# A change to a kernel

A Trainium2 kernel in Tile for eight cores. Each change is traced through the code before it is run; then its result is given, and at the end why.

## The inputs

From the reference program:

~~~python
kernel_name = 'mk_decoder_preln_d1_seqx_r8_6a9439'
~~~

The reference program's inputs, by name, type and shape, before any split over the cores:

~~~text
x: bfloat16 [4, 256, 128]
ctx_1024: bfloat16 [4, 64, 128]
L0_attn_w_qkv: bfloat16 [128, 384]
L0_attn_ln_w: bfloat16 [128]
L0_attn_w_proj: bfloat16 [128, 128]
L0_xattn_ln_gamma: bfloat16 [128]
L0_xattn_ln_beta: bfloat16 [128]
L0_xattn_w_q: bfloat16 [128, 1024]
L0_xattn_w_kv: bfloat16 [128, 2048]
L0_xattn_w_out: bfloat16 [1024, 128]
L0_xattn_b_out: bfloat16 [128]
L0_xattn_gate: bfloat16 [1]
L0_ffn_router_w: bfloat16 [16, 128]
L0_ffn_bias: bfloat16 [16]
L0_ffn_gate_w: bfloat16 [16, 128, 128]
L0_ffn_up_w: bfloat16 [16, 128, 128]
L0_ffn_down_w: bfloat16 [16, 128, 128]
L0_ffn_sh_gate_w: bfloat16 [128, 256]
L0_ffn_sh_up_w: bfloat16 [128, 256]
L0_ffn_sh_down_w: bfloat16 [256, 128]
~~~

## The kernel

This version passes the check below.

~~~python
import ml_dtypes
import numpy as np
import concourse.bass as bass
import concourse.tile as tile
from concourse import mybir
DP = ("core_a", "core_b", "hbm")
F32 = mybir.dt.float32
F32R = mybir.dt.float32r
F16 = mybir.dt.float16
BF = mybir.dt.bfloat16
I32 = mybir.dt.int32
ALU = mybir.AluOpType
ACT = mybir.ActivationFunctionType
AX = mybir.AxisListType
def input_shard_spec():
    return {
        "x": (("core_a", "core_b"), "hbm", None),
        "ctx_1024": (("core_a", "core_b"), None, None),
    }
def _consts():
    p = np.arange(128)
    mask_t = np.where((p[:, None] % 32) > np.arange(32)[None, :], -1e30, 0.0)
    mask_s = np.where(np.arange(32)[None, :] > (p[:, None] % 32), -1e30, 0.0)
    ones_bd = (p[:, None] // 32 == (np.arange(128)[None, :] // 8) % 4).astype(np.float64)
    blk2 = (p[:, None] // 64 == np.arange(2)[None, :]).astype(np.float64)
    c = np.concatenate([mask_t, mask_s, ones_bd, blk2], axis=1)
    return np.ascontiguousarray(c.astype(ml_dtypes.bfloat16))
def kernel(tc: tile.TileContext, ins: dict, outs: list) -> None:
    nc = tc.nc
    sp = nc.sync
    P = 128
    cst = nc.inline_tensor(_consts(), name="kconsts")
    low = nc.inline_tensor(
        np.ascontiguousarray(np.broadcast_to(np.r_[-2.0 - np.arange(16) * 2.0**-19, 3e38], (128, 17)).astype(np.float32)), name="klow"
    )
    with tc.sbuf_pool(name="sb", bufs=1) as sb, tc.psum_pool(name="ps", bufs=1) as ps:
        def st(shape, dt, name):
            return sb.tile(list(shape), dt, name=name)
        def bank(i, shape, dt, name):
            return ps.tile(list(shape), dt, name=name, tag="b%d" % i)
        mine = st([P, 128], BF, "mine")
        every = [st([64, 8, 128], BF, "every%d" % h) for h in range(2)]
        ET = mybir.EngineType
        with tc.manual_schedule(engines={ET.PE, ET.DVE, ET.Activation, ET.Pool, ET.SP}):
            _body(tc, nc, ins, st, bank, cst, low, mine)
        out = outs[0][:, :, :].flatten_outer_dims().rearrange("(p h i) f -> h p i f", h=2, i=8)
        with tc.collective(replica_groups=[list(range(8))], shared_outs=[t[:] for t in every], sems=2) as cc:
            for h in range(2):
                cc.remote_dma_broadcast_einops(
                    every[h][:], mine[64 * h:64 * h + 64, :], remote_sem=cc.sems[h], repeat="R (q i) f -> S (R q) i f", sizes={"i": 8}
                )
            for h in range(2):
                cc.wait_inc(cc.sems[h], 16, acquire=[every[h][:]])
        for h, eng in enumerate((nc.sync, nc.scalar)):
            eng.dma_start(out=out[h], in_=every[h][:])
def _body(tc, nc, ins, st, bank, cst, low, mine):
    P = 128
    pe, act, dve, pool, sp = nc.tensor, nc.scalar, nc.vector, nc.gpsimd, nc.sync
    x_sb = st([P, 128], BF, "x_sb")
    wqkv = st([P, 384], BF, "wqkv")
    ctx = st([64, 128], BF, "ctx")
    cs_t = st([P, 194], BF, "cs_t")
    lnw = st([P, 128], BF, "lnw")
    wkv = st([P, 2048], BF, "wkv")
    wq2 = st([P, 1024], BF, "wq2")
    wp = st([P, 128], BF, "wp")
    wo2 = st([P, 8, 128], BF, "wo2")
    gb = st([P, 2], BF, "gb")
    gate = st([P, 1], BF, "gate")
    bo = st([1, 128], BF, "bo")
    rw = st([16, 128], BF, "rw")
    rbias = st([P, 16], BF, "rbias")
    masked = st([P, 17], F32, "masked")
    gw = st([P, 18, 128], BF, "gw")
    uw = st([P, 18, 128], BF, "uw")
    dw = st([P, 18, 128], BF, "dw")
    sp.dma_start(out=x_sb[:], in_=ins["x"][:, :, :].flatten_outer_dims())
    act.dma_start(out=wqkv[:], in_=ins["L0_attn_w_qkv"][:, :])
    sp.dma_start(out=ctx[:], in_=ins["ctx_1024"][:, :, :].flatten_outer_dims())
    act.dma_start(out=lnw[:], in_=ins["L0_attn_ln_w"][:].unsqueeze(0).broadcast_to([P, 128]))
    sp.dma_start(out=cs_t[:], in_=cst[:, :])
    sp.dma_start(out=wkv[:], in_=ins["L0_xattn_w_kv"][:, :])
    sp.dma_start(out=wq2[:], in_=ins["L0_xattn_w_q"][:, :])
    sp.dma_start(out=wp[:], in_=ins["L0_attn_w_proj"][:, :])
    sp.dma_start(out=wo2[:], in_=ins["L0_xattn_w_out"][:, :].rearrange("(j p) n -> p j n", p=128))
    sp.dma_start(out=gw[:, 16:18, :], in_=ins["L0_ffn_sh_gate_w"][:, :].rearrange("d (s f) -> d s f", s=2))
    sp.dma_start(out=uw[:, 16:18, :], in_=ins["L0_ffn_sh_up_w"][:, :].rearrange("d (s f) -> d s f", s=2))
    sp.dma_start(out=gw[:, 0:16, :], in_=ins["L0_ffn_gate_w"][:, :, :].rearrange("e d f -> d e f"))
    sp.dma_start(out=uw[:, 0:16, :], in_=ins["L0_ffn_up_w"][:, :, :].rearrange("e d f -> d e f"))
    sp.dma_start(out=dw[:, 16:18, :], in_=ins["L0_ffn_sh_down_w"][:, :].rearrange("(s f) d -> f s d", s=2))
    sp.dma_start(out=dw[:, 0:16, :], in_=ins["L0_ffn_down_w"][:, :, :].rearrange("e f d -> f e d"))
    ident_t = st([P, 128], BF, "ident")
    id16_t = st([P, 128], F16, "id16")
    onesf = st([P, 128], BF, "onesf")
    kh = st([P, 4, 136], F16, "kh")
    kl = st([P, 4, 136], F16, "kl")
    vh = st([P, 128], F16, "vh")
    vl = st([P, 128], F16, "vl")
    sel = st([P, 4, 4, 32], F16, "sel")
    qh = st([P, 4, 160], F16, "qh")
    ql = st([P, 4, 160], F16, "ql")
    dve.memset(onesf[:], 1.0)
    pool.affine_select(
        out=ident_t[:], in_=onesf[:], pattern=[[-1, 128]], compare_op=ALU.is_equal, fill=0.0, base=0, channel_multiplier=1
    )
    pool.tensor_copy(id16_t[:], ident_t[:])
    perm = st([P, 128], BF, "perm")
    pool.tensor_copy(
        perm[:].rearrange("p (h q i) -> p q h i", h=2, q=8), ident_t[:].rearrange("p (q h i) -> p q h i", h=2, q=8)
    )
    ident, id16, ones = ident_t[:], id16_t[:], onesf[:]
    c5 = st([P, 4], F32, "c5")
    dve.memset(c5[:, 1:2], 1e-10)
    dve.memset(c5[:, 2:3], -0.5)
    for t in (kh, qh, kl, ql):
        dve.memset(t[:].rearrange("p a x -> p (a x)").bitcast(F32), 0.0)
    dve.tensor_copy(sel[:], id16_t[:].rearrange("p (g k) -> p g k", k=32).unsqueeze(2).broadcast_to([P, 4, 4, 32]))
    pool.dma_start(out=gb[:, 0:1], in_=ins["L0_xattn_ln_gamma"][:].unsqueeze(1))
    pool.dma_start(out=gb[:, 1:2], in_=ins["L0_xattn_ln_beta"][:].unsqueeze(1))
    pool.dma_start(out=gate[:], in_=ins["L0_xattn_gate"][:].unsqueeze(0).broadcast_to([P, 1]))
    w2 = st([P, 128], F32, "w2")
    pool.tensor_tensor(out=w2[:], in0=lnw[:], in1=lnw[:], op=ALU.mult)
    pool.dma_start(out=bo[:], in_=ins["L0_xattn_b_out"][:].unsqueeze(0))
    pool.dma_start(out=rw[:], in_=ins["L0_ffn_router_w"][:, :])
    pool.dma_start(out=rbias[:], in_=ins["L0_ffn_bias"][:].unsqueeze(0).broadcast_to([P, 16]))
    pool.dma_start(out=masked[:], in_=low[:, :])
    mask_t = cs_t[:, 0:32]
    mask_s = cs_t[:, 32:64]
    ones_bd = cs_t[:, 64:192]
    blk2 = cs_t[:, 192:194]
    act.preload_act_table_set("natural_log_exp_and_others")
    def kview(t):
        return t[:, :, 0:128].rearrange("p a (r e) -> p a r e", e=32)[:, :, :, 0:8]
    def qview(t):
        return t[:, :, 0:32]
    def kflat(t, a):
        return t[:].rearrange("p a x -> p (a x)")[:, a * 128:(a + 1) * 128]
    x1t = bank(5, [P, 128], F32, "x1")
    x1 = x1t[:]
    fill_rhs = ones.unsqueeze(1).broadcast_to([P, 2, 128])
    wcount = [0]
    def warm(n, b):
        t = bank(b, [P, 256], F32, "warm%d" % wcount[0])
        wcount[0] += 1
        for k in range(n):
            pe.matmul(t[:], ones, fill_rhs, start=True, stop=True)
    warm(8, 7)
    xT_ps = bank(0, [P, 128], BF, "xT_ps")
    pe.transpose(xT_ps[:], x_sb[:], ident)
    xT = st([P, 128], BF, "xT")
    dve.tensor_copy(xT[:], xT_ps[:])
    warm(1, 7)
    cs_ps = bank(2, [P, 384], F32, "cs_ps")
    csb = st([P, 384], F32, "csb")
    qkv = bank(1, [P, 384], F32, "qkv")
    sl = [slice(128, 256), slice(0, 128), slice(256, 384)]
    for i in range(2):
        pe.matmul(cs_ps[:, sl[i]], ones, wqkv[:, sl[i]], start=True, stop=True)
    for i in range(3):
        pe.matmul(qkv[:, sl[i]], xT[:], wqkv[:, sl[i]], start=True, stop=True)
    cs2_ps = bank(4, [P, 128], F32, "cs2_ps")
    pe.matmul(cs2_ps[:], ones, wqkv[:, sl[2]], start=True, stop=True)
    act.copy(csb[:, sl[0]], cs_ps[:, sl[0]])
    act.copy(csb[:, sl[1]], cs_ps[:, sl[1]])
    act.copy(csb[:, sl[2]], cs2_ps[:])
    pe.matmul(x1, perm[:], x_sb[:], start=True, stop=False, skip_group_check=True)
    cT_ps = bank(6, [P, 64], BF, "cT_ps")
    pe.transpose(cT_ps[:], ctx[:], ident[0:64, 0:64])
    cT = st([P, 64], BF, "cT")
    ST = bank(3, [P, 512], F32, "ST")
    pe.matmul(ST[:], ident, mask_t.unsqueeze(1).broadcast_to([P, 16, 32]), start=True, stop=False)
    warm(4, 7)
    stt = st([P, 6], F32, "stt")
    mv = st([P, 2], F32, "mv")
    nmu = st([P, 1], F32, "nmu")
    epsp = st([P, 1], F32, "epsp")
    qk = st([P, 2, 128], F32, "qk")
    ss = st([P, 3], F32, "ss")
    junk = st([P, 2, 128], F32, "junk")
    dve.bn_stats(stt[:], x_sb[:])
    dve.bn_aggr(mv[:], stt[:])
    dve.tensor_scalar(out=nmu[:], in0=mv[:, 0:1], scalar1=-1.0, scalar2=None, op0=ALU.mult)
    dve.tensor_scalar(out=epsp[:], in0=mv[:, 1:2], scalar1=1e-5, scalar2=1e-6, op0=ALU.add, op1=ALU.mult)
    dve.tensor_scalar(out=ss[:, 2:3], in0=mv[:, 1:2], scalar1=1e-5, scalar2=128.0 * (1.0 - 1e-6), op0=ALU.add, op1=ALU.mult)
    dve.scalar_tensor_tensor(out=qk[:, 1, :], in0=csb[:, 128:256], scalar=nmu[:], in1=qkv[:, 128:256], op0=ALU.mult, op1=ALU.add)
    act.activation(out=junk[:, 1, :], in_=qk[:, 1, :], func=ACT.Square, accum_out=ss[:, 1:2])
    dve.scalar_tensor_tensor(out=qk[:, 0, :], in0=csb[:, 0:128], scalar=nmu[:], in1=qkv[:, 0:128], op0=ALU.mult, op1=ALU.add)
    dve.scalar_tensor_tensor(
        out=junk[:, 0, :], in0=qk[:, 0, :], scalar=1.0, in1=qk[:, 0, :], op0=ALU.mult, op1=ALU.mult, accum_out=ss[:, 0:1]
    )
    lns = st([P, 3], F32, "lns")
    rqk = st([P, 3], F32, "rqk")
    act.activation(out=lns[:], in_=ss[:], func=ACT.Ln, bias=epsp[:], scale=1.0 / 128)
    act.activation(out=rqk[:], in_=lns[:], func=ACT.Exp, scale=-0.5)
    kw = st([P, 128], F32, "kw")
    vc = st([P, 128], F32, "vc")
    dve.scalar_tensor_tensor(out=kw[:], in0=qk[:, 1, :], scalar=float(8.0**-0.5), in1=w2[:], op0=ALU.mult, op1=ALU.mult)
    dve.scalar_tensor_tensor(out=vc[:], in0=csb[:, 256:384], scalar=nmu[:], in1=qkv[:, 256:384], op0=ALU.mult, op1=ALU.add)
    kr = "p (r a d) -> p a r d"
    qr = "p (r e) -> p r e"
    kw_v = kw[:].rearrange(kr, r=4, a=4)
    q_v = qk[:, 0, :].rearrange(qr, r=4)
    dve.tensor_scalar(out=kview(kh), in0=kw_v, scalar1=rqk[:, 1:2], scalar2=None, op0=ALU.mult)
    act.activation(out=qview(qh), in_=q_v, func=ACT.Copy, scale=rqk[:, 0:1])
    kn = st([P, 128], F32, "kn")
    qn = st([P, 128], F32, "qn")
    act.activation(out=qn[:], in_=qk[:, 0, :], func=ACT.Copy, scale=rqk[:, 0:1])
    dve.tensor_scalar(out=kn[:], in0=kw[:], scalar1=rqk[:, 1:2], scalar2=None, op0=ALU.mult)
    dve.tensor_tensor(out=kview(kl), in0=kn[:].rearrange(kr, r=4, a=4), in1=kview(kh), op=ALU.subtract)
    pool.tensor_tensor(out=qview(ql), in0=qn[:].rearrange(qr, r=4), in1=qview(qh), op=ALU.subtract)
    act.activation(out=vh[:], in_=vc[:], func=ACT.Copy, scale=rqk[:, 2:3])
    def gv(t):
        return t[:].rearrange("p g (a k) -> p a g k", k=32)
    def pv(t, o):
        return t[:, o:o + 4, :].rearrange("p a (g k) -> p a g k", k=32)
    S = bank(1, [P, 512], F32, "S")
    thk_ps = bank(0, [P, 4, 128], F16, "thk_ps")
    thq_ps = bank(4, [P, 4, 128], F16, "thq_ps")
    tlk_ps = bank(2, [P, 4, 128], F16, "tlk_ps")
    kTh = st([P, 4, 128], F16, "kTh")
    qTh = st([P, 4, 128], F16, "qTh")
    kTl = st([P, 4, 128], F16, "kTl")
    qTl = st([P, 4, 128], F16, "qTl")
    pe.matmul(S[:], ident, mask_s.unsqueeze(1).broadcast_to([P, 16, 32]), start=True, stop=False)
    warm(3, 7)
    for t, src in ((thk_ps, kh), (thq_ps, qh), (tlk_ps, kl)):
        for a in range(4):
            pe.transpose(t[:, a, :], kflat(src, a), id16)
    dve.tensor_copy(cT[:], cT_ps[:])
    tlq_ps = bank(6, [P, 4, 128], F16, "tlq_ps")
    for a in range(4):
        pe.transpose(tlq_ps[:, a, :], kflat(ql, a), id16)
    dve.tensor_copy(gv(kTh), pv(thk_ps, 0))
    act.copy(gv(qTh)[:, 2:4], pv(thq_ps, 0)[:, 2:4])
    dve.tensor_copy(gv(qTh)[:, 0:2], pv(thq_ps, 0)[:, 0:2])
    dve.scalar_tensor_tensor(out=vl[:], in0=vc[:], scalar=rqk[:, 2:3], in1=vh[:], op0=ALU.mult, op1=ALU.subtract)
    act.copy(gv(kTl), pv(tlk_ps, 0))
    act.copy(gv(qTl), pv(tlq_ps, 0))
    k2_ps = bank(0, [P, 8, 64], F32, "k2_ps")
    for g in range(4):
        pe.matmul(S[:, 128 * g:128 * g + 128], qTh[:, g, :], kTh[:, g, :], start=False, stop=(g == 3))
    for g in range(4):
        pe.matmul(ST[:, 128 * g:128 * g + 128], kTh[:, g, :], qTh[:, g, :], start=False, stop=False)
    vbh = st([P, 4, 128], F16, "vbh")
    vbl = st([P, 4, 128], F16, "vbl")
    def vb_mm(src, dst):
        for g in range(4):
            pe.matmul(dst[:, g, :], sel[:, g, :, :].rearrange("p a k -> p (a k)"), src[:], start=True, stop=True)
    for kt, qt in ((kTl, qTh),):
        for g in range(4):
            pe.matmul(ST[:, 128 * g:128 * g + 128], kt[:, g, :], qt[:, g, :], start=False, stop=False)
    vbh_ps = bank(7, [P, 4, 128], F32, "vbh_ps")
    vb_mm(vh, vbh_ps)
    for j in range(8):
        pe.matmul(k2_ps[:, j, :], wkv[:, 128 * j:128 * j + 128], cT[:], start=True, stop=True)
    for kt, qt in ((kTh, qTl),):
        for g in range(4):
            pe.matmul(ST[:, 128 * g:128 * g + 128], kt[:, g, :], qt[:, g, :], start=False, stop=False)
    tg = st([P, 2], F32, "tg")
    bt = st([1, 128], F32R, "bt")
    one1 = st([1, 128], F32R, "one1")
    pool.tensor_copy(one1[:], onesf[0:1, :])
    nm = st([P, 16], BF, "nm")
    dve.tensor_reduce(nm[:], S[:].rearrange("p (g k) -> p g k", k=32), axis=AX.X, op=ALU.max, negate=True)
    k2 = st([P, 8, 64], F16, "k2")
    v2 = st([P, 8, 64], F16, "v2")
    act.activation(out=tg[:, 0:1], in_=gate[:], func=ACT.Exp, scale=2.0)
    act.activation(out=k2[:], in_=k2_ps[:], func=ACT.Copy, scale=0.125)
    for g in range(4):
        for a in range(4):
            i = 4 * g + a
            pe.matmul(
                ST[32 * a:32 * a + 32, 128 * g:128 * g + 128],
                nm[:, i:i + 1].broadcast_to([P, 32]),
                ident,
                start=False,
                stop=(g == 3),
            )
    vbl_ps = bank(2, [P, 4, 128], F32, "vbl_ps")
    vb_mm(vl, vbl_ps)
    v2_ps = bank(6, [P, 8, 64], F32, "v2_ps")
    for j in range(8):
        pe.matmul(v2_ps[:, j, :], wkv[:, 1024 + 128 * j:1024 + 128 * j + 128], cT[:], start=True, stop=True)
    PT = st([P, 4, 128], F16, "PT")
    act.activation(out=PT[:].rearrange("p g c -> p (g c)"), in_=ST[:], func=ACT.Exp)
    wqT_ps = bank(1, [P, 4, 128], BF, "wqT_ps")
    wqT2_ps = bank(3, [P, 4, 128], BF, "wqT2_ps")
    for j in range(4):
        pe.transpose(wqT_ps[:, j, :], wq2[:, 128 * j:128 * j + 128], ident)
    wqT = st([P, 8, 128], BF, "wqT")
    dve.tensor_tensor(out=vbh[:], in0=vbh_ps[:], in1=ones_bd.unsqueeze(1).broadcast_to([P, 4, 128]), op=ALU.mult)
    dve.tensor_tensor(out=vbl[:], in0=vbl_ps[:], in1=ones_bd.unsqueeze(1).broadcast_to([P, 4, 128]), op=ALU.mult)
    dve.tensor_scalar(out=tg[:, 0:1], in0=tg[:, 0:1], scalar1=1.0, scalar2=None, op0=ALU.add)
    dve.tensor_copy(wqT[:, 0:4, :], wqT_ps[:])
    dve.reciprocal(tg[:, 1:2], tg[:, 0:1])
    dve.tensor_scalar(out=tg[:, 0:1], in0=tg[:, 1:2], scalar1=-2.0, scalar2=1.0, op0=ALU.mult, op1=ALU.add)
    L_ps = bank(0, [P, 128], F32, "L_ps")
    for r in range(4):
        pe.matmul(
            L_ps[32 * r:32 * r + 32, :], ones_bd[:, 32 * r:32 * r + 32], PT[:, :, 32 * r:32 * r + 32], start=True, stop=True
        )
    rL = st([P, 128], F32, "rL")
    lnL = st([P, 128], F32, "lnL")
    act.activation(out=lnL[:], in_=L_ps[:], func=ACT.Ln)
    act.activation(out=rL[:], in_=lnL[:], func=ACT.Exp, scale=-1.0)
    act.copy(v2[:], v2_ps[:])
    yT = bank(4, [P, 128], F32, "yT")
    for g in range(4):
        for vb, first in ((vbh, True), (vbl, False)):
            for r in range(4):
                o = yT[32 * r:32 * r + 32, 32 * g:32 * g + 32]
                pe.matmul(o, vb[:, g, 32 * r:32 * r + 32], PT[:, g, 32 * r:32 * r + 32], start=first, stop=not first)
    for j in range(4):
        pe.transpose(wqT2_ps[:, j, :], wq2[:, 512 + 128 * j:640 + 128 * j], ident)
    wpr = st([P, 128], F32R, "wpr")
    pool.tensor_copy(wpr[:], wp[:])
    gbf = st([P, 2], F32, "gbf")
    pool.tensor_copy(gbf[:], gb[:])
    gs = st([P, 8], F32, "gs")
    pool.memset(gs[:, 4:8], -3e38)
    th1 = st([P, 17], F32, "th1")
    pool.memset(th1[:, 16:17], 2e-20)
    bias2 = st([P, 4, 2, 4], F32, "bias2")
    bias2v = bias2[:].rearrange("p g d e -> p g (d e)")
    for d in range(2):
        pool.tensor_scalar(
            out=bias2[:, :, d, :], in0=rbias[:].rearrange("p (g e) -> p g e", e=4), scalar1=2.0, scalar2=1.0, op0=ALU.mult, op1=ALU.add
        )
    yn = st([P, 128], F32R, "yn")
    q4 = "p (q h i) -> p q h i"
    dve.tensor_tensor(
        out=yn[:].rearrange("p (h q i) -> p q h i", h=2, q=8),
        in0=yT[:].rearrange(q4, h=2, q=8),
        in1=rL[:].rearrange(q4, h=2, q=8),
        op=ALU.mult,
    )
    dve.tensor_copy(wqT[:, 4:8, :], wqT2_ps[:])
    dve.tensor_scalar(out=bt[:], in0=bo[:], scalar1=tg[0:1, 0:1], scalar2=None, op0=ALU.mult)
    G = st([P, 2, 512], F16, "G")
    U = st([P, 2, 4, 128], F16, "U")
    gps = [bank(2, [P, 8, 64], F32, "gp0"), bank(0, [P, 8, 64], F32, "gp1")]
    for j in range(4):
        for par in range(2):
            pe.matmul(
                gps[par][:, j, :], wqT[64 * par:64 * par + 64, j, :], k2[64 * par:64 * par + 64, j, :], start=True, stop=True
            )
    pe.matmul(x1, yn[:], wpr[:], start=False, stop=True, skip_group_check=True)
    for j in range(4, 8):
        for par in range(2):
            pe.matmul(
                gps[par][:, j, :], wqT[64 * par:64 * par + 64, j, :], k2[64 * par:64 * par + 64, j, :], start=True, stop=True
            )
    act.copy(G[:, 0, :], gps[0][:].rearrange("p j k -> p (j k)"))
    def layer_stats(src, tag):
        s6 = st([P, 6], F32, "s6" + tag)
        m2 = st([P, 2], F32, "m2" + tag)
        dve.bn_stats(s6[:], src)
        dve.bn_aggr(m2[:], s6[:])
        return m2
    ups = [bank(6, [P, 4, 128], F32, "up0"), bank(7, [P, 4, 128], F32, "up1")]
    for par in range(2):
        for j in range(8):
            h2 = j % 2
            pe.matmul(
                ups[par][64 * h2:64 * h2 + 64, j // 2, :],
                v2[64 * par:64 * par + 64, j, :],
                wo2[64 * par:64 * par + 64, j, :],
                start=True,
                stop=True,
            )
    rwT_ps = bank(3, [P, 16], BF, "rwT_ps")
    pe.transpose(rwT_ps[:], rw[:], ident[0:16, 0:16])
    warm(8, 4)
    mv2 = layer_stats(x1, "b")
    ln2 = st([P, 1], F32, "ln2")
    rstd2 = st([P, 1], F32, "rstd2")
    act.activation(out=ln2[:], in_=mv2[:, 1:2], func=ACT.Ln, bias=c5[:, 1:2], scale=1.0 + 1e-5)
    act.activation(out=rstd2[:], in_=ln2[:], func=ACT.Exp, scale=-0.5)
    rwT = st([P, 16], BF, "rwT")
    act.activation(out=rwT[:], in_=rwT_ps[:], func=ACT.Copy, scale=0.5)
    act.copy(G[:, 1, :], gps[1][:].rearrange("p j k -> p (j k)"))
    act.activation(out=U[:, 0, :, :], in_=ups[0][:], func=ACT.Copy, scale=tg[:, 0:1])
    act.activation(out=U[:, 1, :, :], in_=ups[1][:], func=ACT.Copy, scale=tg[:, 0:1])
    xn2 = st([P, 128], F16, "xn2")
    dve.tensor_scalar(out=xn2[:], in0=x1, scalar1=mv2[:, 0:1], scalar2=rstd2[:], op0=ALU.subtract, op1=ALU.mult)
    xn2_ps = bank(3, [P, 128], F16, "xn2_ps")
    pe.transpose(xn2_ps[:], xn2[:], id16)
    xnT = st([P, 128], F16, "xnT")
    warm(3, 4)
    dve.tensor_scalar(out=xnT[:], in0=xn2_ps[:], scalar1=gbf[:, 0:1], scalar2=gbf[:, 1:2], op0=ALU.mult, op1=ALU.add)
    S2 = [bank(1, [P, 512], F32, "S2a"), bank(4, [P, 512], F32, "S2b")]
    ST2 = [bank(2, [P, 4, 128], F32, "ST2a"), bank(0, [P, 4, 128], F32, "ST2b")]
    for par in range(2):
        pe.matmul(S2[par][:], xnT[:], G[:, par, :], start=True, stop=True)
    for par in range(2):
        for jj in range(4):
            pe.matmul(ST2[par][:, jj, :], G[:, par, 128 * jj:128 * jj + 128], xnT[:], start=(jj == 0), stop=False)
    nm2 = st([P, 2, 8], BF, "nm2")
    PT2 = st([P, 2, 4, 128], F16, "PT2")
    rl = st([P, 16], F16, "rl")
    PN = st([P, 2, 4, 128], F16, "PN")
    l_ps = [None, None]
    rlB = [None, None]
    for par in range(2):
        dve.tensor_reduce(nm2[:, par, :], S2[par][:].rearrange("p (h k) -> p h k", k=64), axis=AX.X, op=ALU.max, negate=True)
        for j in range(8):
            h2 = j % 2
            pe.matmul(
                ST2[par][64 * h2:64 * h2 + 64, j // 2, :],
                nm2[:, par, j:j + 1].broadcast_to([P, 64]),
                ident,
                start=False,
                stop=(j >= 6),
            )
        act.activation(out=PT2[:, par, :, :], in_=ST2[par][:], func=ACT.Exp)
    act.preload_act_table_set("silu_and_others")
    def denominators_mm(par):
        l_ps[par] = bank(3 if par == 0 else 1, [P, 8], F32, "l_ps%d" % par)
        for jj in range(4):
            pe.matmul(l_ps[par][:, 2 * jj:2 * jj + 2], PT2[:, par, jj, :], blk2, start=True, stop=True)
    def recip(par):
        with nc.allow_low_precision(reason="fp16 softmax denominators"):
            dve.reciprocal(rl[:, 8 * par:8 * par + 8], l_ps[par][:])
    def spread(par):
        rlB[par] = bank(6 if par == 0 else 4, [P, 4, 128], F16, "rlB%d" % par)
        for j in range(8):
            h2 = j % 2
            pe.transpose(
                rlB[par][64 * h2:64 * h2 + 64, j // 2, :], rl[:, 8 * par + j:8 * par + j + 1].broadcast_to([P, 64]), id16
            )
    warm(1, 7)
    denominators_mm(0)
    recip(0)
    pe.matmul(x1, one1[:], bt[:], start=False, stop=False, skip_group_check=True)
    rs_ps = bank(1, [P, 16], F32, "rs_ps")
    pe.matmul(rs_ps[:], ones, rwT[:], start=True, stop=True)
    nrs = st([P, 16], F32, "nrs")
    dve.tensor_scalar(out=nrs[:], in0=rs_ps[:], scalar1=-1.0, scalar2=None, op0=ALU.mult)
    x1T_t = bank(2, [P, 128], F32, "x1T")
    x1T = x1T_t[:]
    pe.matmul(x1T, x_sb[:], perm[:], start=True, stop=False)
    pe.matmul(x1T, wpr[:], yn[:], start=False, stop=False)
    pe.matmul(x1T, bt[:], one1[:], start=False, stop=False)
    spread(0)
    denominators_mm(1)
    recip(1)
    dve.tensor_tensor(out=PN[:, 0, :, :], in0=rlB[0][:], in1=PT2[:, 0, :, :], op=ALU.mult)
    spread(1)
    dve.tensor_tensor(out=PN[:, 1, :, :], in0=rlB[1][:], in1=PT2[:, 1, :, :], op=ALU.mult)
    def u_mm(par, lo, hi):
        for jj in range(lo, hi):
            pe.matmul(x1, PN[:, par, jj, :], U[:, par, jj, :], start=False, stop=(par == 1 and jj == 3), skip_group_check=True)
    def uT_mm(par, lo, hi):
        for jj in range(lo, hi):
            pe.matmul(x1T, U[:, par, jj, :], PN[:, par, jj, :], start=False, stop=(par == 1 and jj == 3))
    u_mm(0, 0, 4)
    uT_mm(0, 0, 1)
    u_mm(1, 0, 4)
    uT_mm(0, 1, 4)
    uT_mm(1, 0, 4)
    s63 = st([P, 6], F32, "s6c")
    mv3 = st([P, 2], F32, "m2c")
    xh = st([P, 128], BF, "xh")
    xl = st([P, 128], BF, "xl")
    dve.bn_stats(s63[:], x1)
    act.copy(xh[:], x1T)
    dve.bn_aggr(mv3[:], s63[:])
    rstd3 = st([P, 1], F32, "rstd3")
    v3 = st([P, 1], F32, "v3")
    dve.tensor_scalar(out=v3[:], in0=mv3[:, 1:2], scalar1=1e-5, scalar2=None, op0=ALU.add)
    pool.tensor_tensor(out=rstd3[:], in0=v3[:], in1=c5[:, 2:3], op=ALU.pow)
    dve.tensor_tensor(out=xl[:], in0=x1T, in1=xh[:], op=ALU.subtract)
    warm(4, 7)
    lg = bank(4, [P, 16], F32, "lg")
    pe.matmul(lg[:], xh[:], rwT[:], start=True, stop=False)
    pe.matmul(lg[:], xl[:], rwT[:], start=False, stop=True)
    lgc = st([P, 16], F32, "lgc")
    dve.scalar_tensor_tensor(out=lgc[:], in0=nrs[:], scalar=mv3[:, 0:1], in1=lg[:], op0=ALU.mult, op1=ALU.add)
    th = st([P, 16], F32, "th")
    act.activation(out=th[:], in_=lgc[:], func=ACT.Tanh, scale=rstd3[:])
    hh = st([P, 128], BF, "hh")
    dve.tensor_scalar(out=hh[:], in0=x1, scalar1=mv3[:, 0:1], scalar2=rstd3[:], op0=ALU.subtract, op1=ALU.mult)
    warm(4, 7)
    hT_ps = bank(4, [P, 128], BF, "hT_ps")
    pe.transpose(hT_ps[:], hh[:], ident)
    hT = st([P, 128], BF, "hT")
    act.copy(hT[:], hT_ps[:])
    grp = [(16, 2), (0, 4), (4, 4), (8, 4), (12, 4)]
    GB = [3, 1, 2, 0, 2]
    UB = [3, 6, 7, 1, 3]
    gp_t, up_t, sg_t, a1_t, us_t, a2_t = [{} for _ in range(6)]
    def gateup(i):
        gate_mm(i)
        up_mm(i)
    def gate_mm(i):
        e0, n = grp[i]
        if i == 0:
            both = bank(3, [P, 4, 128], F32, "gups0")
            gp_t[0], up_t[0] = both[:, 0:2, :], both[:, 2:4, :]
        else:
            gp_t[i] = bank(GB[i], [P, n, 128], F32, "gps%d" % i)
        for k in range(n):
            pe.matmul(gp_t[i][:, k, :], gw[:, e0 + k, :], hT[:], start=True, stop=True)
    def up_mm(i):
        e0, n = grp[i]
        if i > 0:
            up_t[i] = bank(UB[i], [P, n, 128], F32, "ups%d" % i)
        for k in range(n):
            pe.matmul(up_t[i][:, k, :], uw[:, e0 + k, :], hT[:], start=True, stop=True)
    def silu(i):
        sg_t[i] = st([P, grp[i][1], 128], BF, "sg%d" % i)
        act.activation(out=sg_t[i][:], in_=gp_t[i][:], func=ACT.Silu)
    def up_copy(i):
        us_t[i] = st([P, grp[i][1], 128], BF, "us%d" % i)
        act.copy(us_t[i][:], up_t[i][:])
    def a1(i, eng):
        a1_t[i] = st([P, grp[i][1], 128], BF, "a1%d" % i)
        eng.tensor_tensor(out=a1_t[i][:], in0=us_t[i][:] if i in us_t else up_t[i][:], in1=sg_t[i][:], op=ALU.mult)
    gateup(0)
    silu(0)
    s2 = st([P, 4, 2, 4], F32, "s2")
    thv = th[:].rearrange("p (g e) -> p g e", e=4)
    dve.tensor_tensor(out=s2[:], in0=thv.unsqueeze(2).broadcast_to([P, 4, 2, 4]), in1=bias2[:], op=ALU.add)
    s2f = s2[:].rearrange("p g d e -> p g (d e)")
    pr = st([P, 4, 6], F32, "pr")
    dve.tensor_tensor(out=pr[:, :, 0:4], in0=s2f[:, :, 0:4], in1=s2f[:, :, 1:5], op=ALU.add)
    dve.tensor_tensor(out=pr[:, :, 4:6], in0=s2f[:, :, 0:2], in1=s2f[:, :, 2:4], op=ALU.add)
    dve.tensor_scalar(out=th1[:, 0:16], in0=th[:], scalar1=1.0, scalar2=None, op0=ALU.add)
    dve.tensor_reduce(gs[:, 0:4], pr[:], axis=AX.X, op=ALU.max)
    gateup(1)
    silu(1)
    gateup(2)
    silu(2)
    up_copy(2)
    a1(2, pool)
    t8 = st([P, 8], F32, "t8")
    dve.max(t8[:], gs[:])
    gm = st([P, 4], I32, "gm")
    dve.tensor_scalar(out=gm[:], in0=gs[:, 0:4], scalar1=t8[:, 1:2], scalar2=None, op0=ALU.is_ge)
    dve.copy_predicated(
        masked[:, 0:16].rearrange("p (g e) -> p g e", e=4), gm[:].unsqueeze(2).broadcast_to([P, 4, 4]), s2f[:, :, 0:4]
    )
    e8 = st([P, 8], F32, "e8")
    dve.max(e8[:], masked[:, 0:16])
    a1(0, dve)
    tw = st([P, 17], BF, "tw")
    tws = st([P, 1], F32, "tws")
    dve.scalar_tensor_tensor(out=tw[:], in0=masked[:], scalar=e8[:, 3:4], in1=th1[:], op0=ALU.is_ge, op1=ALU.mult, accum_out=tws[:])
    cB = [bank(4, [P, 8, 128], BF, "cBa"), None]
    def spread_cw(h):
        for e in range(8):
            pe.transpose(cB[h][:, e, :], tw[:, 8 * h + e:8 * h + e + 1].broadcast_to([P, 128]), ident)
    def down(i, src, acc, first, last):
        e0, n = grp[i]
        for k in range(n):
            pe.matmul(acc, src[:, k, :], dw[:, e0 + k, :], start=first and k == 0, stop=last and k == n - 1, skip_group_check=True)
    gate_mm(3)
    up_mm(3)
    silu(3)
    spread_cw(0)
    a1(1, dve)
    gate_mm(4)
    silu(4)
    down(0, a1_t[0], x1, False, True)
    x2s = st([P, 128], F32, "x2s")
    cB[1] = bank(6, [P, 8, 128], BF, "cBb")
    spread_cw(1)
    up_mm(4)
    up_copy(4)
    act.copy(x2s[:], x1)
    routed = bank(7, [P, 128], F32, "routed")
    def a2(i):
        a2_t[i] = st([P, 4, 128], BF, "a2%d" % i)
        o = 4 * ((i - 1) % 2)
        dve.tensor_tensor(out=a2_t[i][:], in0=cB[(i - 1) // 2][:, o:o + 4, :], in1=a1_t[i][:], op=ALU.mult)
    rtw = st([P, 1], F32, "rtw")
    dve.reciprocal(rtw[:], tws[:])
    dve.tensor_scalar(out=rtw[:], in0=rtw[:], scalar1=2.5, scalar2=None, op0=ALU.mult)
    a2(1)
    a1(3, dve)
    down(1, a2_t[1], routed[:], True, False)
    a2(2)
    down(2, a2_t[2], routed[:], False, False)
    a2(3)
    down(3, a2_t[3], routed[:], False, False)
    a1(4, dve)
    a2(4)
    down(4, a2_t[4], routed[:], False, True)
    dve.scalar_tensor_tensor(out=mine[:], in0=routed[:], scalar=rtw[:], in1=x2s[:], op0=ALU.mult, op1=ALU.add)
~~~

## The check

Each version is built for the chip and then run in the instruction-level simulator with its race detector on. The run must end, and the outputs must be finite and agree with the reference within bounds. A version can fail by a data race, a semaphore race, a deadlock, NaN or inf, wrong values, a read of memory that it has not written, or a refusal by the build. The simulator fills memory that was never written with NaN and refuses most reads of bytes that still belong to an earlier tile. Tile gives a tile its slot at its first write; tiles of one tag take their slots in the order in which the code first writes them, while other ready work may be reordered; a deadlock over slots is found when the kernel is built.

## Change 1, to the kernel above

~~~diff
--- before.py
+++ after.py
@@ -39,20 +39,15 @@
         def bank(i, shape, dt, name):
             return ps.tile(list(shape), dt, name=name, tag="b%d" % i)
         mine = st([P, 128], BF, "mine")
-        every = [st([64, 8, 128], BF, "every%d" % h) for h in range(2)]
+        every = st([P, 8, 128], BF, "every")
         ET = mybir.EngineType
         with tc.manual_schedule(engines={ET.PE, ET.DVE, ET.Activation, ET.Pool, ET.SP}):
             _body(tc, nc, ins, st, bank, cst, low, mine)
-        out = outs[0][:, :, :].flatten_outer_dims().rearrange("(p h i) f -> h p i f", h=2, i=8)
-        with tc.collective(replica_groups=[list(range(8))], shared_outs=[t[:] for t in every], sems=2) as cc:
-            for h in range(2):
-                cc.remote_dma_broadcast_einops(
-                    every[h][:], mine[64 * h:64 * h + 64, :], remote_sem=cc.sems[h], repeat="R (q i) f -> S (R q) i f", sizes={"i": 8}
-                )
-            for h in range(2):
-                cc.wait_inc(cc.sems[h], 16, acquire=[every[h][:]])
-        for h, eng in enumerate((nc.sync, nc.scalar)):
-            eng.dma_start(out=out[h], in_=every[h][:])
+        with tc.collective(replica_groups=[list(range(8))], shared_outs=[every[:]], sems=1) as cc:
+            (recv,) = cc.sems
+            cc.remote_dma_broadcast_einops(every[:], mine[:], remote_sem=recv, repeat="R (q i) f -> S (R q) i f", sizes={"i": 8})
+            cc.wait_inc(recv, 16, acquire=[every[:]])
+        sp.dma_start(out=outs[0][:, :, :].flatten_outer_dims().rearrange("(p i) f -> p i f", i=8), in_=every[:])
 def _body(tc, nc, ins, st, bank, cst, low, mine):
     P = 128
     pe, act, dve, pool, sp = nc.tensor, nc.scalar, nc.vector, nc.gpsimd, nc.sync
@@ -104,10 +99,6 @@
         out=ident_t[:], in_=onesf[:], pattern=[[-1, 128]], compare_op=ALU.is_equal, fill=0.0, base=0, channel_multiplier=1
     )
     pool.tensor_copy(id16_t[:], ident_t[:])
-    perm = st([P, 128], BF, "perm")
-    pool.tensor_copy(
-        perm[:].rearrange("p (h q i) -> p q h i", h=2, q=8), ident_t[:].rearrange("p (q h i) -> p q h i", h=2, q=8)
-    )
     ident, id16, ones = ident_t[:], id16_t[:], onesf[:]
     c5 = st([P, 4], F32, "c5")
     dve.memset(c5[:, 1:2], 1e-10)
@@ -163,7 +154,7 @@
     act.copy(csb[:, sl[0]], cs_ps[:, sl[0]])
     act.copy(csb[:, sl[1]], cs_ps[:, sl[1]])
     act.copy(csb[:, sl[2]], cs2_ps[:])
-    pe.matmul(x1, perm[:], x_sb[:], start=True, stop=False, skip_group_check=True)
+    pe.matmul(x1, ident, x_sb[:], start=True, stop=False, skip_group_check=True)
     cT_ps = bank(6, [P, 64], BF, "cT_ps")
     pe.transpose(cT_ps[:], ctx[:], ident[0:64, 0:64])
     cT = st([P, 64], BF, "cT")
@@ -218,7 +209,8 @@
     thq_ps = bank(4, [P, 4, 128], F16, "thq_ps")
     tlk_ps = bank(2, [P, 4, 128], F16, "tlk_ps")
     kTh = st([P, 4, 128], F16, "kTh")
-    qTh = st([P, 4, 128], F16, "qTh")
+    qTh2 = [st([P, 2, 128], F16, "qTh%d" % h) for h in range(2)]
+    qTh = [qTh2[g // 2][:, g % 2, :] for g in range(4)]
     kTl = st([P, 4, 128], F16, "kTl")
     qTl = st([P, 4, 128], F16, "qTl")
     pe.matmul(S[:], ident, mask_s.unsqueeze(1).broadcast_to([P, 16, 32]), start=True, stop=False)
@@ -231,28 +223,27 @@
     for a in range(4):
         pe.transpose(tlq_ps[:, a, :], kflat(ql, a), id16)
     dve.tensor_copy(gv(kTh), pv(thk_ps, 0))
-    act.copy(gv(qTh)[:, 2:4], pv(thq_ps, 0)[:, 2:4])
-    dve.tensor_copy(gv(qTh)[:, 0:2], pv(thq_ps, 0)[:, 0:2])
+    act.copy(gv(qTh2[1]), pv(thq_ps, 0)[:, :, 2:4])
+    dve.tensor_copy(gv(qTh2[0]), pv(thq_ps, 0)[:, :, 0:2])
     dve.scalar_tensor_tensor(out=vl[:], in0=vc[:], scalar=rqk[:, 2:3], in1=vh[:], op0=ALU.mult, op1=ALU.subtract)
     act.copy(gv(kTl), pv(tlk_ps, 0))
     act.copy(gv(qTl), pv(tlq_ps, 0))
     k2_ps = bank(0, [P, 8, 64], F32, "k2_ps")
+    for j in range(8):
+        pe.matmul(k2_ps[:, j, :], wkv[:, 128 * j:128 * j + 128], cT[:], start=True, stop=True)
     for g in range(4):
-        pe.matmul(S[:, 128 * g:128 * g + 128], qTh[:, g, :], kTh[:, g, :], start=False, stop=(g == 3))
+        pe.matmul(S[:, 128 * g:128 * g + 128], qTh[g], kTh[:, g, :], start=False, stop=(g == 3))
     for g in range(4):
-        pe.matmul(ST[:, 128 * g:128 * g + 128], kTh[:, g, :], qTh[:, g, :], start=False, stop=False)
+        pe.matmul(ST[:, 128 * g:128 * g + 128], kTh[:, g, :], qTh[g], start=False, stop=False)
     vbh = st([P, 4, 128], F16, "vbh")
     vbl = st([P, 4, 128], F16, "vbl")
     def vb_mm(src, dst):
         for g in range(4):
             pe.matmul(dst[:, g, :], sel[:, g, :, :].rearrange("p a k -> p (a k)"), src[:], start=True, stop=True)
-    for kt, qt in ((kTl, qTh),):
-        for g in range(4):
-            pe.matmul(ST[:, 128 * g:128 * g + 128], kt[:, g, :], qt[:, g, :], start=False, stop=False)
     vbh_ps = bank(7, [P, 4, 128], F32, "vbh_ps")
     vb_mm(vh, vbh_ps)
-    for j in range(8):
-        pe.matmul(k2_ps[:, j, :], wkv[:, 128 * j:128 * j + 128], cT[:], start=True, stop=True)
+    for g in range(4):
+        pe.matmul(ST[:, 128 * g:128 * g + 128], kTl[:, g, :], qTh[g], start=False, stop=False)
     for kt, qt in ((kTh, qTl),):
         for g in range(4):
             pe.matmul(ST[:, 128 * g:128 * g + 128], kt[:, g, :], qt[:, g, :], start=False, stop=False)
@@ -327,13 +318,7 @@
             out=bias2[:, :, d, :], in0=rbias[:].rearrange("p (g e) -> p g e", e=4), scalar1=2.0, scalar2=1.0, op0=ALU.mult, op1=ALU.add
         )
     yn = st([P, 128], F32R, "yn")
-    q4 = "p (q h i) -> p q h i"
-    dve.tensor_tensor(
-        out=yn[:].rearrange("p (h q i) -> p q h i", h=2, q=8),
-        in0=yT[:].rearrange(q4, h=2, q=8),
-        in1=rL[:].rearrange(q4, h=2, q=8),
-        op=ALU.mult,
-    )
+    dve.tensor_tensor(out=yn[:], in0=yT[:], in1=rL[:], op=ALU.mult)
     dve.tensor_copy(wqT[:, 4:8, :], wqT2_ps[:])
     dve.tensor_scalar(out=bt[:], in0=bo[:], scalar1=tg[0:1, 0:1], scalar2=None, op0=ALU.mult)
     G = st([P, 2, 512], F16, "G")
@@ -350,7 +335,6 @@
             pe.matmul(
                 gps[par][:, j, :], wqT[64 * par:64 * par + 64, j, :], k2[64 * par:64 * par + 64, j, :], start=True, stop=True
             )
-    act.copy(G[:, 0, :], gps[0][:].rearrange("p j k -> p (j k)"))
     def layer_stats(src, tag):
         s6 = st([P, 6], F32, "s6" + tag)
         m2 = st([P, 2], F32, "m2" + tag)
@@ -370,7 +354,7 @@
             )
     rwT_ps = bank(3, [P, 16], BF, "rwT_ps")
     pe.transpose(rwT_ps[:], rw[:], ident[0:16, 0:16])
-    warm(8, 4)
+    warm(6, 4)
     mv2 = layer_stats(x1, "b")
     ln2 = st([P, 1], F32, "ln2")
     rstd2 = st([P, 1], F32, "rstd2")
@@ -378,6 +362,7 @@
     act.activation(out=rstd2[:], in_=ln2[:], func=ACT.Exp, scale=-0.5)
     rwT = st([P, 16], BF, "rwT")
     act.activation(out=rwT[:], in_=rwT_ps[:], func=ACT.Copy, scale=0.5)
+    act.copy(G[:, 0, :], gps[0][:].rearrange("p j k -> p (j k)"))
     act.copy(G[:, 1, :], gps[1][:].rearrange("p j k -> p (j k)"))
     act.activation(out=U[:, 0, :, :], in_=ups[0][:], func=ACT.Copy, scale=tg[:, 0:1])
     act.activation(out=U[:, 1, :, :], in_=ups[1][:], func=ACT.Copy, scale=tg[:, 0:1])
@@ -395,6 +380,10 @@
     for par in range(2):
         for jj in range(4):
             pe.matmul(ST2[par][:, jj, :], G[:, par, 128 * jj:128 * jj + 128], xnT[:], start=(jj == 0), stop=False)
+    rs_ps = bank(3, [P, 16], F32, "rs_ps")
+    pe.matmul(rs_ps[:], ones, rwT[:], start=True, stop=True)
+    nrs = st([P, 16], F32, "nrs")
+    act.activation(out=nrs[:], in_=rs_ps[:], func=ACT.Copy, scale=-1.0)
     nm2 = st([P, 2, 8], BF, "nm2")
     PT2 = st([P, 2, 4, 128], F16, "PT2")
     rl = st([P, 16], F16, "rl")
@@ -413,6 +402,7 @@
                 stop=(j >= 6),
             )
         act.activation(out=PT2[:, par, :, :], in_=ST2[par][:], func=ACT.Exp)
+        warm(2, 7)
     act.preload_act_table_set("silu_and_others")
     def denominators_mm(par):
         l_ps[par] = bank(3 if par == 0 else 1, [P, 8], F32, "l_ps%d" % par)
@@ -432,20 +422,18 @@
     denominators_mm(0)
     recip(0)
     pe.matmul(x1, one1[:], bt[:], start=False, stop=False, skip_group_check=True)
-    rs_ps = bank(1, [P, 16], F32, "rs_ps")
-    pe.matmul(rs_ps[:], ones, rwT[:], start=True, stop=True)
-    nrs = st([P, 16], F32, "nrs")
-    dve.tensor_scalar(out=nrs[:], in0=rs_ps[:], scalar1=-1.0, scalar2=None, op0=ALU.mult)
+    warm(1, 7)
+    denominators_mm(1)
+    recip(1)
+    spread(0)
+    dve.tensor_tensor(out=PN[:, 0, :, :], in0=rlB[0][:], in1=PT2[:, 0, :, :], op=ALU.mult)
+    warm(2, 7)
+    spread(1)
     x1T_t = bank(2, [P, 128], F32, "x1T")
     x1T = x1T_t[:]
-    pe.matmul(x1T, x_sb[:], perm[:], start=True, stop=False)
+    pe.matmul(x1T, x_sb[:], ident, start=True, stop=False)
     pe.matmul(x1T, wpr[:], yn[:], start=False, stop=False)
     pe.matmul(x1T, bt[:], one1[:], start=False, stop=False)
-    spread(0)
-    denominators_mm(1)
-    recip(1)
-    dve.tensor_tensor(out=PN[:, 0, :, :], in0=rlB[0][:], in1=PT2[:, 0, :, :], op=ALU.mult)
-    spread(1)
     dve.tensor_tensor(out=PN[:, 1, :, :], in0=rlB[1][:], in1=PT2[:, 1, :, :], op=ALU.mult)
     def u_mm(par, lo, hi):
         for jj in range(lo, hi):
~~~

### Trace

1. Hunks in order.
 - Output tail: `every` becomes one [128, 8, 128] BF tile, with one broadcast, one semaphore, one wait and one store.
 - `perm` and its pool copy go.
 - x1's first matmul takes `ident`.
 - qTh splits into two [P, 2, 128] tiles plus a list of slices.
 - The two qTh copies split by g; the k2_ps matmuls (bank 0) move ahead of S; the kTl matmuls move after `vb_mm(vh, vbh_ps)`.
 - yn is written without permuted views.
 - `act.copy(G[:, 0, :], ...)` moves after rwT; `warm(8, 4)` becomes `warm(6, 4)`.
 - rs_ps moves from bank 1 to bank 3, earlier, and nrs goes to ACT.
 - `warm(2, 7)` is added in the par loop.
 - denominators_mm(1) and recip(1) move ahead of spread(0); x1T (bank 2) moves after spread(1) and uses `ident`; more warms on bank 7.

2. Row order of the output. Before, perm column 64h+8q+i held identity column 16q+8h+i, so row (h,q,i) of mine was token 16q+8h+i. It went to every[h][8R+q, i] and out row 16(8R+q)+8h+i = 128R+token. Now row t of mine is token t = 8q+i with q in 0..15. It goes to partition 16R+q, index i, and out row 8(16R+q)+i = 128R+t. First: R=0, t=0 gives 0. Middle: R=3, t=77 gives q=9, i=5, partition 57, row 461 = 384+77. Last: R=7, t=127 gives 1023. The mapping is the same.

3. Does every user of the permutation change together? x1 is `ident` times x_sb, giving x in token order. `dve.tensor_tensor(out=yn[:], in0=yT[:], in1=rL[:], op=ALU.mult)` leaves columns 32g+k, the token order of yT and of L_ps (PT's columns 32r..32r+31 over four g). x1T is x_sb.T @ ident plus wpr.T @ yn, so both accumulators agree. Cross attention gives every token all 64 ctx keys with no mask, so nothing there depended on row order. No use of `perm` or `q4` remains.

4. Collective. `sp` is defined in kernel as `nc.sync`. The einops shapes: R=8, q=16, i=8, f=128, so (R q)=128 partitions, matching every. The wait is for 16, the same value each half's broadcast met on its own semaphore, from the same eight ranks. How the helper forms its increments is not printed, but nothing printed makes 16 depend on the row count. The store follows `acquire=[every[:]]`. One broadcast call per semaphore means no sharing of a count with another call.

5. qTh split, shapes. gv on [P, 2, 128] gives [P, a=4, g=2, k=32]. `pv(thq_ps, 0)[:, :, 2:4]` is [P, 4, 2, 32] too. Element (a, g', k) lands at qTh2[1][:, g', 32a+k] from thq_ps[:, a, 32(g'+2)+k]; before, it was qTh[:, g, 32a+k] from thq_ps[:, a, 32g+k]. Thus qTh[0], qTh[1] come from DVE and qTh[2], qTh[3] from ACT, each fully written (4·32 columns) before PE reads. The later loop that indexes `qt[:, g, :]` now has only qTl, still a tile, so the list is never indexed that way.

6. Do ACT and DVE collide reading thq_ps in bank 4? The Trainium skill's PSUM page says two engines reading one bank and quadrant at once raise a collision. Both reads are of one tile, and Tile orders any pair of two engines on one bank within a tensor. That closes it.

7. k2_ps moved ahead of S. Tag b0 order is xT_ps, thk_ps, k2_ps. Its first write needs thk_ps's reader, `dve.tensor_copy(gv(kTh), pv(thk_ps, 0))`, and cT, from an earlier DVE copy. Neither waits on S or k2, so no cycle. `act.activation(out=k2[:], ...)` still follows. Then b0 goes to L_ps after k2's read, as before.

8. ST accumulation. The kTl products are now after vb_mm, which writes bank 7. ST in bank 3 was opened by `start=True` over all 512 columns; the later adds all have `start=False`. The moved one remains before the nm matmuls that stop, so the sum is the same. vbh_ps needs the warm tiles of bank 7 finished, all PE work in order, and vh from ACT.

9. G[:, 0] copy later. gp0 is bank 2 and the next b2 tile is ST2a. Its first write is `ST2[par][:, jj, :]`, after S2. ACT order is now Ln, Exp, rwT, G0, G1, U0, U1. Ln needs mv2 from x1, whose matmuls were issued before; rwT needs rwT_ps from PE, before. PE work before S2 that needs ACT is xn2's chain on rstd2, which precedes G0. No loop of waits. `warm(6, 4)` only writes a scratch tile after yT's reader.

10. rs_ps in bank 3. b3 order: ST, wqT2_ps, rwT_ps, xn2_ps, rs_ps, l_ps0, gups0. xn2_ps's reader is the xnT tensor_scalar, already required by S2. rs_ps's reader is `act.activation(out=nrs[:], in_=rs_ps[:], func=ACT.Copy, scale=-1.0)`, ahead of the two PT2 Exps on ACT. l_ps0 needs PT2[0] anyway, so it waits on an ACT instruction later than nrs. Value: -1 times the sum, as DVE gave, in fp32. Copy is in every table set, so the position before the silu preload is harmless. lgc reads nrs long after.

11. New warms on bank 7. The first in par 0 needs up1's reader, the U[:, 1] copy on ACT, which precedes nrs and the Exps. That copy needs tg and ups only. Warm tiles have no readers, so the next one needs only PE's own completion. Names come from wcount, so they are distinct. Next b7 user is ups2, then routed.

12. Denominators and spreads. PE: l_ps0, bt into x1, warm, l_ps1, spread(0), warm(2, 7), spread(1), x1T. l_ps1's bank 1 follows S2a directly, whose reader is the first tensor_reduce. DVE: recip(0), recip(1), PN0, PN1. recip(1) waits for l_ps1, issued on PE before spread(0), so PE never waits for PN0 ahead of it. rlB0 takes bank 6 after up0's reader; rlB1 takes bank 4 after S2b's reader. Both rl halves are written before being read.

13. x1T. Bank 2 follows ST2a, read by Exp of par 0. The group is opened by `start=True` on a full [128, 128] output and everything after adds; no other group sits in the bank until gps2. `pe.matmul(x1T, x_sb[:], ident, ...)` is bf16 with bf16; the F32R pairs are unchanged. Its readers xh and xl come after uT_mm. x1's bt add remains after layer_stats and xn2 read x1, before u_mm.

14. Space: one every of 2048 bytes replaces two of 2048, and perm is gone; usage shrinks.

15. Weighing. No fault was found in order, slots, shapes or values. The riskiest new access is the single 128-row broadcast with its wait of 16, closed by `cc.wait_inc(recv, 16, acquire=[every[:]])` with the row arithmetic of step 2; next is rs_ps in bank 3, closed by nrs's place ahead of the Exps. The forecast is a pass.

Verdict before the run: it passes the check (chance of passing: 94 in 100).

### Result

The version passed the check.

## Why change 1 passed

A near version deadlocked:

~~~text
concourse.bass_interp.DeadlockException: Deadlock detected!
Tile l_ps1_559 (needed by I-560, InstMatmult from kernel.py::406) is waiting for a slot of tag 'b1' of pool 'ps' (bufs=1); all of that tag's slots are held by rs_ps_554.
If the tiles on a line above must be live at the same time, raise bufs= for their tag or give some of them another tag.
Core 0, ins I-561, InstMatmult from kernel.py::406 deadlocked waiting for instruction I-560, InstMatmult from kernel.py::406 to start in instruction I-561
Core 0, ins I-562, InstMatmult from kernel.py::406 deadlocked waiting for instruction I-561, InstMatmult from kernel.py::406 to start in instruction I-562
[cut]
~~~

From that version to this one:

~~~diff
--- before.py
+++ after.py
@@ -381,4 +381,8 @@
         for jj in range(4):
             pe.matmul(ST2[par][:, jj, :], G[:, par, 128 * jj:128 * jj + 128], xnT[:], start=(jj == 0), stop=False)
+    rs_ps = bank(3, [P, 16], F32, "rs_ps")
+    pe.matmul(rs_ps[:], ones, rwT[:], start=True, stop=True)
+    nrs = st([P, 16], F32, "nrs")
+    act.activation(out=nrs[:], in_=rs_ps[:], func=ACT.Copy, scale=-1.0)
     nm2 = st([P, 2, 8], BF, "nm2")
     PT2 = st([P, 2, 4, 128], F16, "PT2")
@@ -419,7 +423,4 @@
     recip(0)
     pe.matmul(x1, one1[:], bt[:], start=False, stop=False, skip_group_check=True)
-    rs_ps = bank(1, [P, 16], F32, "rs_ps")
-    pe.matmul(rs_ps[:], ones, rwT[:], start=True, stop=True)
-    nrs = st([P, 16], F32, "nrs")
     warm(1, 7)
     denominators_mm(1)
@@ -434,5 +435,4 @@
     pe.matmul(x1T, wpr[:], yn[:], start=False, stop=False)
     pe.matmul(x1T, bt[:], one1[:], start=False, stop=False)
-    dve.tensor_scalar(out=nrs[:], in0=rs_ps[:], scalar1=-1.0, scalar2=None, op0=ALU.mult)
     dve.tensor_tensor(out=PN[:, 1, :, :], in0=rlB[1][:], in1=PT2[:, 1, :, :], op=ALU.mult)
     def u_mm(par, lo, hi):
~~~

The riskiest spot is bank 1 between S2a and l_ps1. The code issues `denominators_mm(1)` and `recip(1)` before `spread(0)`, so the b1 tile before l_ps1 must be released without waiting for anything queued behind `recip(1)` on DVE. Here rs_ps sits in bank 3, and `act.activation(out=nrs[:], in_=rs_ps[:], func=ACT.Copy, scale=-1.0)` stands ahead of both PT2 Exps. l_ps0, the next b3 tile, needs PT2[0] anyway, so that reader adds no cycle, and b1 passes straight from S2a to l_ps1.

The near version put rs_ps in bank 1 before `denominators_mm(1)`, with its only reader, `dve.tensor_scalar(out=nrs[:], ...)`, placed after the x1T matmuls and so behind `recip(1)` on DVE. The message says l_ps1_559, needed by I-560, waits for tag 'b1', held by rs_ps_554. `recip(1)` reads l_ps1, so the release waits for the tile that waits for the release. The printed part of the message does not show the DVE half of the cycle, so it is read from the code.

The rule comes from the message and the code: with bufs=1, under a manual schedule, a tile's last reader must not be queued behind work that needs the tag's next tile. Output rows also hold: the store waits through `acquire=[every[:]]`, eight senders adding 2 each to reach 16.

The trace in hindsight. The forecast was right. Steps 10 and 12 decided it: rs_ps leaves through bank 3 ahead of the Exps, l_ps1 follows S2a directly, and recip(1) needs nothing later on PE.

Step 11 is false in "Next b7 user is ups2": two `warm(4, 7)` calls write bank 7 after the added warms and before ups2. They have no readers, so nothing changes. Step 9 names only rstd2 as ACT work that PE needs before S2; xn2_ps also takes bank 3 only after the rwT copy on ACT has read rwT_ps, and that copy precedes G0 as well, so the conclusion stands.

Recounted and correct: the rows 0, 461 and 1023 of step 2, the 2048-byte tile of step 14, and the slot orders of b0, b1 and b3 as far as they are listed (b3 goes on to ups4). Step 4 rested on an unprinted helper; the pass settles its count of 16 in the simulator, and it comes from 8 senders adding 2. What the eight cores do on a chip was not run.

To carry over. When a change moves a PSUM tile to another tag with bufs=1 or reorders its reader under a manual schedule, check that the last reader of the tag's previous tile is not queued behind an instruction that needs the tag's next tile.
